# A change to a kernel

A Trainium2 kernel in raw Bass. Each change is traced through the code before it is run; then its result is given, and at the end why.

## The inputs

The reference program's inputs, by name, type and shape:

~~~text
x: float32 [32, 512, 64, 64]
L0_conv_conv1_w: float32 [128, 512]
L0_conv_bn1_g: float32 [128]
L0_conv_bn1_b: float32 [128]
L0_conv_bn1_m: float32 [128]
L0_conv_bn1_v: float32 [128]
L0_conv_q_w: float32 [64, 128]
L0_conv_bnq_g: float32 [64]
L0_conv_bnq_b: float32 [64]
L0_conv_bnq_m: float32 [64]
L0_conv_bnq_v: float32 [64]
L0_conv_k_w: float32 [16, 128]
L0_conv_v_w: float32 [32, 128]
L0_conv_bnv_g: float32 [32]
L0_conv_bnv_b: float32 [32]
L0_conv_bnv_m: float32 [32]
L0_conv_bnv_v: float32 [32]
L0_conv_emb: float32 [16, 15, 15]
L0_conv_bn2_g: float32 [128]
L0_conv_bn2_b: float32 [128]
L0_conv_bn2_m: float32 [128]
L0_conv_bn2_v: float32 [128]
L0_conv_conv3_w: float32 [512, 128]
L0_conv_bn3_g: float32 [512]
L0_conv_bn3_b: float32 [512]
L0_conv_bn3_m: float32 [512]
L0_conv_bn3_v: float32 [512]
~~~

## The kernel

This version passes the check below. Parts that the changes do not touch are left out, as marked.

~~~python
from contextlib import ExitStack
import concourse.bass as bass
from concourse import mybir
F32 = mybir.dt.float32
BF16 = mybir.dt.bfloat16
ALU = mybir.AluOpType
ACT = mybir.ActivationFunctionType
AX_X = mybir.AxisListType.X
P = 128
EPS = 1e-5
GROUPS = 32
R = 15
PAD = (R - 1) // 2
BY, BX = 8, 8
PIX = BY * BX
WY, WX = BY + R - 1, BX + R - 1
WIN = WY * WX
NT = 4
LASTW = WIN - (NT - 1) * P
NPART = 3
SPLIT = [(0, 0), (1, 0), (2, 0), (0, 1), (1, 1), (0, 2)]
CHUNK = 1024
STAT_STEPS = [4, 5, 6, 7, 9, 10, 11, 12]
GN_AFTER = {13: "gmean", 14: "gvar", 15: "bias1"}
ROWS = 2
PARTS = BY // ROWS
POOL_TILES = [1, 2, 4, 6, 8, 10, 12, 13]
EXP_AFTER = 3
SUM_AFTER = 1
VECTOR_PART = 1
WGEN_AT = [0, 3, 6, 9]
def front_order():
    return ["c0", "c1", "q0", "k0", "c2", "q1", "k1", "c3", "q2", "k2", "q3", "k3"]
def lambda_order(with_stats):
    order = []
    for i in range(16):
        if i < 15:
            order += [f"w{i + 1}.{part}" for part in range(PARTS)]
        if with_stats and i in GN_AFTER:
            order.append(GN_AFTER[i])
    return order
LEAD = [f"w0.{part}" for part in range(PARTS)] + ["cl"]
LEAD_AT = {12: 1, 13: 1, 14: 1, 15: 2}
def output_order(with_lead):
    order, lead = [], list(LEAD)
    for n in range(16):
        order.append(f"o{n // 4}.{n % 4}")
        for _ in range(LEAD_AT.get(n, 0) if with_lead else 0):
            order.append(lead.pop(0))
    return order
def lambda_block(nc, x, w1, bn1, wq, bnq, wk, wv, bnv, emb, bn2, w3, bn3, out):
    B, C, H, W = x.shape
    N = H * W
    CT = C // P
    MID = w1.shape[0]
    QC = wq.shape[0]
    DK = wk.shape[0]
    DV = wv.shape[0]
    HEADS = QC // DK
    KV = DV + DK
    NCH = N // CHUNK
    HALF = 512
    NBY, NXB = H // BY, W // BX
    XQ = 2
    NQ = NXB // XQ
    NBLK = NBY * XQ
    UNITS = NQ * NT
    assert MID == P and HEADS * DV == P and DV == 32 and NCH == 4 and CT == 4 and NQ == 4
    XM = (H + 2 * PAD + BY - 1) // BY
    WPAD = W + 2 * PAD
    PT = N // P
    CPG = C // GROUPS
    KC = LASTW + DK
    ECOLS = WX + BX
    EOFF = BX * WY
# ... lines 76 to 78 left out
    with ctx:
        def sb(name, shape, dt=F32):
            return ctx.enter_context(nc.sbuf_tensor(name, shape, dt))
        def sem(name):
            return ctx.enter_context(nc.semaphore(name))
        X = sb("X", [P, NCH, CT, CHUNK])
        region = sb("region", [P, 2 * NBLK * HEADS * PIX])
        Q = sb("Q", [len(SPLIT) * DK, HEADS, N], BF16)
        h2 = sb("h2", [P, N])
        V = sb("V", [P, NT, NXB, NBY * DV])
        vX = sb("vX", [W, BY, XM, DV])
        vD = nc.dram_tensor("v_windows", (WPAD, WY, NBY * DV), F32, kind="Internal").ap()
        vS = sb("vS", [P, PT, DV])
        kS = sb("kS", [P, PT, DK])
        T = sb("T", [P, CHUNK])
        w1T = sb("w1T", [P, CT, MID])
        w1e = sb("w1e", [P, CT, MID])
        w3T = sb("w3T", [P, CT, P])
        wqT = sb("wqT", [P, QC])
        wkvT = sb("wkvT", [P, KV])
        grp = sb("grp", [P, P])
        ident = sb("ident", [P, P])
        qD = nc.dram_tensor("q_parts", (QC, NPART, N), BF16, kind="Internal").ap()
# ... lines 102 to 107 left out
        psc = sb("psc", [P, 8])
        pbi = sb("pbi", [P, 8])
# ... lines 110 to 124 left out
        Wt = region[:, :].rearrange("p (u b n) -> p u b n", u=2, n=HEADS * PIX)
        h1 = region[:, 0:2 * CHUNK].rearrange("p (u n) -> p u n", u=2)
        q0 = region[0:QC, 2 * CHUNK:2 * CHUNK + N // 2].bitcast(BF16)
        q12 = region[QC:2 * QC, 2 * CHUNK:2 * CHUNK + N].bitcast(BF16).rearrange("p (a n) -> p a n", a=2)
        r1 = region[QC:2 * QC, 2 * CHUNK + N:4 * CHUNK + N].rearrange("p (u n) -> p u n", u=2)
        Qv = Q[:, :, :].rearrange("p h (yb yo xb xo) -> p h xb yb yo xo", yo=BY, xb=NXB, xo=BX)
        h2v = h2[:, :].rearrange("p (y x) -> p y x", x=W)
        Vv = V[:, :, :, :].rearrange("p t xb (yb v) -> p t xb yb v", v=DV)
        o = 0
        w1r = region[:, o:o + C]; o += C
        w3r = region[:, o:o + CT * P].rearrange("p (t n) -> p t n", t=CT); o += CT * P
        wqr = region[0:QC, o:o + MID]; o += MID
        wkvr = region[0:KV, o:o + MID]; o += MID
        vbb = region[0:DV, o:o + P]; o += P
        NE = len(SPLIT) * DK
        RR = R * R
# ... lines 141 to 146 left out
        ring = [ctx.enter_context(nc.psum_tensor(f"ring{i}", [P, CHUNK], F32)) for i in range(3)]
        acc = [ctx.enter_context(nc.psum_tensor(f"acc{i}", [P, HALF], F32)) for i in range(2)]
# ... lines 149 to 186 left out
        setup_zero = sem("setup_zero")
        half_relu = sem("half_relu")
        pool_out = sem("pool_out")
        w_by_act = sem("w_by_act")
        w_by_dve = sem("w_by_dve")
        half_done = sem("half_done")
        h2_ready = sem("h2_ready")
        out_ready = sem("out_ready")
        dve_link = sem("dve_link")
        HEAD = 1
        N_VOUT = -(-WY // BY)
        VEC_TILES = [n for n in range(NCH * CT) if n not in POOL_TILES]
        W_ACT = (PARTS - 1) * UNITS + 1
        NPOOL, NVEC = len(POOL_TILES), len(VEC_TILES)
        GN_USES = ["gmean", "gvar", "bias1"]
        FRONT = front_order()
        LAM = lambda_order(True)
        LAM_END = lambda_order(False)
        OUT = output_order(True)
        OUT_END = output_order(False)
        FIRST = len(GN_USES + FRONT + LEAD)
        PER = len(LAM) + len(FRONT) + len(OUT)
        assert PER % 3 == 0
        class Uses:
            def __init__(self, order, start, it):
                self.order, self.it = order, it
                self.at = {name: n for n, (name, _b) in enumerate(order)}
                self.start = start
            def slot(self, name):
                return (self.start + self.at[name]) % 3
            def full(self, name):
                return self.it * (PER // 3) + (self.start + self.at[name]) // 3 + 1
            def before(self, name):
                n = self.at[name] - 3
                return self.order[n] if n >= 0 else None
# ... lines 222 to 242 left out
        def images(order, b):
            return [(name, b) for name in order]
        def uses_before_loop():
            return Uses(images(GN_USES + FRONT + LEAD, 0), 0, 0)
        def uses_in_loop(b):
            order = [(name, b + 1 if name in GN_USES else b) for name in LAM] + images(FRONT, b + 1)
            return Uses(order + [(name, b + 1 if name in LEAD else b) for name in OUT], FIRST, b)
        def uses_after_loop():
            return Uses(images(LAM_END + OUT_END, B - 1), FIRST, B - 1)
        block = ctx.enter_context(nc.Block())
        @block.sync
        def _(sp):
            def load_x(b, j):
                sp.dma_start(X[:, j, :, :], xv[b, :, :, j * CHUNK:(j + 1) * CHUNK]).then_inc(x_in[j], 16)
            def store_q(b, j):
                sp.wait_ge(qparts_ready, b * NCH + j + 1)
                cols = slice(j * CHUNK, (j + 1) * CHUNK)
                sp.dma_start(qD[:, 0, cols], q0[:, cols]).then_inc(q_out, 16)
                sp.dma_start(qD[:, 1:NPART, cols], q12[:, :, cols]).then_inc(q_out, 16)
            def spread(b):
                sp.wait_ge(vx_ready, b * BY + BY)
                for a in range(0, WY, BY):
                    n = min(BY, WY - a)
# ... lines 266 to 273 left out
                row = NBY * DV
                for t in range(NT):
                    n = P if t < NT - 1 else LASTW
                    p0 = 0 if t < NT - 1 else DK
                    src = bass.AP(vD.tensor, t * P * row, [[row, n], [BX * WY * row, NXB], [1, row]])
                    sp.dma_start(V[p0:p0 + n, t, :, :], src).then_inc(v_in, 16)
            def during_lambda(b, last):
                if not last:
                    for j in range(NCH):
                        sp.wait_ge(out_done[j], b * (16 * CT) + HEAD)
                        load_x(b + 1, j)
            def during_output(b):
                for j in range(NCH):
                    for t in range(CT):
                        n = j * CT + t
                        if n in POOL_TILES:
                            sp.wait_ge(pool_out, b * NPOOL + HEAD + POOL_TILES.index(n) + 1)
                        else:
                            sp.wait_ge(out_ready, b * NVEC + VEC_TILES.index(n) + 1)
                        sp.dma_start(ov[b, :, t, j * CHUNK:(j + 1) * CHUNK],
                                     X[:, j, t, :]).then_inc(out_done[j], 16)
            def reload(b, j):
                sp.dma_start(X[:, j, :, :], xv[b, :, :, j * CHUNK:(j + 1) * CHUNK]).then_inc(res_in[j], 16)
            for j in range(NCH):
                sp.sem_inc(out_done[j], HEAD)
# ... lines 299 to 301 left out
            sp.dma_start(wqr, wq).then_inc(setup_in, 16)
            sp.dma_start(wkvr[0:DV, :], wv).then_inc(setup_in, 16)
            sp.dma_start(wkvr[DV:KV, :], wk).then_inc(setup_in, 16)
            for g in range(len(SPLIT)):
                sp.dma_start(emb6[g * DK:(g + 1) * DK, :], emb.rearrange("k a b -> k (a b)")).then_inc(setup_in, 16)
# ... lines 307 to 319 left out
            for x0 in (0, PAD + W):
                for a in range(0, WY, BY):
                    n = min(BY, WY - a)
                    sp.dma_start(vD[x0:x0 + PAD, a:a + n, :],
                                 vX[0:PAD, 0:n, 0:NBY, :].rearrange("x r m v -> x r (m v)")).then_inc(setup_vd, 16)
            sp.wait_ge(setup_vd, 2 * N_VOUT * 16)
            for j in range(NCH):
# ... lines 327 to 342 left out
            for j in range(NCH):
                sp.wait_ge(out_done[j], e * (16 * CT) + HEAD)
                reload(e, j)
            during_output(e)
            for j in range(NCH):
                sp.wait_ge(out_done[j], B * 16 * CT + HEAD)
        N_SETUP_IN = 16 * (5 + len(SPLIT) + 16 + 4 * CT)
        @block.tensor
        def _(pe):
            def take(u, name):
                s = u.slot(name)
                prior = u.before(name)
                if prior:
                    pe.wait_ge(*moved(*prior))
                return ring[s], ring_full[s]
            def gn_product(u, b, name):
                if name == "gmean":
                    pe.wait_ge(stats_ready, b * 2 + 1)
                    dst, full = take(u, name)
                    nc.tensor.matmul(dst[:, 0:CT], grp[:, :], mv[:, :, 0], start=True, stop=True).then_inc(full, 1)
                elif name == "gvar":
                    pe.wait_ge(stats_ready, b * 2 + 2)
                    dst, full = take(u, name)
                    nc.tensor.matmul(dst[:, 0:CT], grp[:, :], gve[:, :], start=True, stop=True).then_inc(full, 1)
                else:
                    pe.wait_ge(w1e_ready, b + 1)
                    dst, full = take(u, name)
                    for c in range(CT):
                        last = nc.tensor.matmul(dst[:, 0:1], w1e[:, c, :], gmean[:, c:c + 1],
                                                start=(c == 0), stop=(c == CT - 1))
                    last.then_inc(full, 1)
            def front(u, b):
                for name in FRONT:
                    kind, j = name[0], int(name[1])
                    if kind == "c":
                        if j == 0:
                            for i in range(NCH):
                                pe.wait_ge(x_in[i], b * 16 + 16)
                        dst, full = take(u, name)
                        for hh in range(CHUNK // HALF):
                            for c in range(CT):
                                last = nc.tensor.matmul(dst[:, hh * HALF:(hh + 1) * HALF], w1e[:, c, :],
                                                        X[:, j, c, hh * HALF:(hh + 1) * HALF],
                                                        start=(c == 0), stop=(c == CT - 1))
                        last.then_inc(full, 1)
                    elif kind == "q":
                        pe.wait_ge(h1_ready, b * NCH + j + 1)
                        dst, full = take(u, name)
                        for hh in range(CHUNK // HALF):
                            last = nc.tensor.matmul(dst[0:QC, hh * HALF:(hh + 1) * HALF], wqT[:, :],
                                                    h1[:, j % 2, hh * HALF:(hh + 1) * HALF], start=True, stop=True)
                        last.then_inc(full, 1)
                    else:
                        dst, full = take(u, name)
                        for i in range(CHUNK // P):
                            last = nc.tensor.matmul(dst[:, i * KV:(i + 1) * KV], h1[:, j % 2, i * P:(i + 1) * P],
                                                    wkvT[:, :], start=True, stop=True)
                        last.then_inc(full, 1)
            def weights(u, i, part):
                q, t = divmod(i, NT)
                dst, full = take(u, f"w{i}.{part}")
                n = HEADS * NBLK
                for k in range(ROWS * BX):
                    yo, xo = part * ROWS + k // BX, k % BX
                    if t < NT - 1:
                        e0 = EOFF + t * P - xo * WY - yo
                        lhsT = Epad[:, e0:e0 + P]
                    else:
                        lhsT = Elast[:, yo * BX + xo, :]
                    last = nc.tensor.matmul(dst[:, k * n:(k + 1) * n], lhsT,
                                            Qv[:, :, XQ * q:XQ * (q + 1), :, yo, xo],
                                            start=(k * n % HALF == 0), stop=True, skip_group_check=True)
                last.then_inc(full, 1)
            def lead(u, b, name):
                if name == "cl":
                    pe.wait_ge(soft_ready, b * NCH + NCH)
                    dst, full = take(u, name)
                    for i in range(PT):
                        last = nc.tensor.matmul(dst[0:DK, 0:DV], kS[:, i, :], vS[:, i, :],
                                                start=(i == 0), stop=(i == PT - 1))
                    last.then_inc(full, 1)
                else:
                    if name == LEAD[0]:
                        pe.wait_ge(q_in, b * (16 * len(SPLIT)) + 16 * len(SPLIT))
                    weights(u, 0, LEAD.index(name))
            def lam(u, b, with_stats):
                pe.wait_ge(whole_sum, b * NVEC + HEAD)
                pe.wait_ge(cl_ready, b + 1)
                pe.wait_ge(v_in, b * (16 * NT) + 16 * NT)
                for i in range(UNITS):
                    q, t = divmod(i, NT)
                    k = P if t < NT - 1 else KC
                    pe.wait_ge(w_by_act, b * W_ACT + (PARTS - 1) * (i + 1) + 1)
                    if i:
                        pe.wait_ge(w_by_dve, b * (UNITS - 1) + i)
                    if i == NT - 1:
                        pe.wait_ge(content_ready, b + 1)
                    for blk in range(NBLK):
                        if i < UNITS - 1 and blk in WGEN_AT:
                            weights(u, i + 1, WGEN_AT.index(blk))
                        xbi, yb = divmod(blk, NBY)
                        if t == 0 and yb == 0:
                            pe.wait_ge(h2_ready, b * NXB + HEAD + max(XQ * (q - 1) + xbi + 1, 0))
                        for h in range(HEADS):
                            last = nc.tensor.matmul(acc[xbi][h * DV:(h + 1) * DV, yb * PIX:(yb + 1) * PIX],
                                                    Vv[0:k, t, XQ * q + xbi, yb, :],
                                                    Wt[0:k, (i + 1) % 2, blk, h * PIX:(h + 1) * PIX],
                                                    start=(t == 0 and yb == 0), stop=(t == NT - 1),
                                                    skip_group_check=True)
                        if yb == NBY - 1:
                            last.then_inc(half_done, 1)
                    if with_stats and i in GN_AFTER:
                        gn_product(u, b + 1, GN_AFTER[i])
            def output(u, b, order):
                pe.wait_ge(h2_ready, b * NXB + HEAD + NXB)
                for name in order:
                    if name in LEAD:
                        lead(u, b + 1, name)
                        continue
                    j, t = (int(a) for a in name[1:].split("."))
                    dst, full = take(u, name)
                    for hh in range(CHUNK // HALF):
                        n0 = j * CHUNK + hh * HALF
                        last = nc.tensor.matmul(dst[:, hh * HALF:(hh + 1) * HALF], w3T[:, t, :],
                                                h2[:, n0:n0 + HALF], start=True, stop=True)
                    last.then_inc(full, 1)
            pe.wait_ge(setup_scaled, 1)
            pe.wait_ge(setup_pool, 3)
            for c in range(CT):
                nc.tensor.matmul(ring[0][:, c * P:(c + 1) * P], w1r[:, c * P:(c + 1) * P], ident[:, :],
                                 start=True, stop=True)
# ... lines 474 to 477 left out
            nc.tensor.matmul(ring[1][:, QC:QC + KV], wkvr, ident[0:KV, 0:KV], start=True, stop=True)
            nc.tensor.matmul(ring[1][:, P:P + DV], vbb, ident[0:DV, 0:DV], start=True, stop=True).then_inc(setup_pe, 1)
            u = uses_before_loop()
            for name in GN_USES:
# ... lines 482 to 492 left out
            output(u, B - 1, OUT_END)
        def move_weights(engine_copy, u, i, part):
            m = P if i % NT < NT - 1 else KC
            n = ROWS * BX
            src = ring[u.slot(f"w{i}.{part}")][0:m, :].rearrange("m (k h b) -> m h b k", k=n, h=HEADS)
            dst = Wt[0:m, (i + 1) % 2, :, :].rearrange("m b (h y k) -> m h b y k", h=HEADS, k=n)[:, :, :, part, :]
            return engine_copy(dst, src)
        @block.scalar
        def _(act):
            def full(u, name):
                act.wait_ge(ring_full[u.slot(name)], u.full(name))
                return ring[u.slot(name)]
            def sqrt_of_var(b):
                act.wait_ge(gvar_ready, b + 1)
                nc.scalar.activation(gsq[:, :], gvar[:, :], ACT.Sqrt).then_inc(sqrt_done, 1)
            def front(u, b):
                for name in FRONT:
                    kind, j = name[0], int(name[1])
                    if kind == "c":
                        if j == 0:
                            act.wait_ge(nb1_ready, b + 1)
                        if j >= 2:
                            act.wait_ge(ring_full[u.slot(f"k{j - 2}")], u.full(f"k{j - 2}"))
                        src = full(u, name)
                        nc.scalar.activation(h1[:, j % 2, :], src[:, :], ACT.Relu, bias=nb1[:, 0:1])\
                            .then_inc(h1_ready, 1)
                    elif kind == "q":
                        src = full(u, name)
                        nc.scalar.activation(q0[:, j * CHUNK:(j + 1) * CHUNK], src[0:QC, :], ACT.Identity,
                                             bias=pbi[0:QC, 2:3]).then_inc(qh_ready, 1)
                    else:
                        act.wait_ge(r1_ready, b * NCH + j + 1)
                        nc.scalar.copy(q12[:, 0, j * CHUNK:(j + 1) * CHUNK], r1[:, j % 2, :]).then_inc(qm_done, 1)
                        if j:
                            softmax_exp(b, j - 1)
                act.wait_ge(vs_ready, b * NCH + NCH)
                for r in range(BY):
                    m0 = 0 if r >= PAD else 1
                    y0 = m0 * BY + r - PAD
                    odd = y0 % 2
                    nc.scalar.copy(vX[:, r, m0:m0 + NBY, :],
                                   vS[W * odd:W * (odd + 1), y0 // 2:PT:BY // 2, :]).then_inc(vx_ready, 1)
                    if r == EXP_AFTER:
                        softmax_exp(b, NCH - 1)
            def softmax_exp(b, j):
                cols = slice(j * (CHUNK // P), (j + 1) * (CHUNK // P))
                act.wait_ge(kmax_done, b * NCH + j + 1)
                nc.scalar.activation(kS[:, cols, :], kS[:, cols, :], ACT.Exp).then_inc(kexp_done, 1)
            def lead(u, name):
                src = full(u, name)
                if name == "cl":
                    nc.scalar.copy(clS[:, :], src[0:DK, 0:DV]).then_inc(cl_ready, 1)
                else:
                    move_weights(nc.scalar.copy, u, 0, LEAD.index(name)).then_inc(w_by_act, 1)
            def lam(u, b, with_stats):
                act.wait_ge(pool_out, b * NPOOL + HEAD)
                def move(i):
                    for part in range(PARTS):
                        if part != VECTOR_PART:
                            full(u, f"w{i}.{part}")
                            move_weights(nc.scalar.copy, u, i, part).then_inc(w_by_act, 1)
                for i in range(UNITS):
                    if i < UNITS - 1:
                        move(i + 1)
                    q, t = divmod(i, NT)
                    if t == NT - 1:
                        for xbi in range(XQ):
                            act.wait_ge(half_done, b * (XQ * UNITS) + XQ * i + xbi + 1)
                            x0 = (q * XQ + xbi) * BX
                            nc.scalar.activation(h2v[:, :, x0:x0 + BX],
                                                 acc[xbi][:, :].rearrange("p (y x) -> p y x", x=BX), ACT.Relu,
                                                 bias=pbi[:, 1:2], scale=psc[:, 1:2]).then_inc(h2_ready, 1)
                    if with_stats and GN_AFTER.get(i) == "gvar":
                        sqrt_of_var(b + 1)
            def output(u, b, order):
                for name in order:
                    if name in LEAD:
                        lead(u, name)
                        continue
                    j, t = (int(a) for a in name[1:].split("."))
                    if j * CT + t in POOL_TILES:
                        i = POOL_TILES.index(j * CT + t)
                        act.wait_ge(half_sum, b * NPOOL + HEAD + i + 1)
                        nc.scalar.activation(h1[:, i % 2, :], h1[:, i % 2, :], ACT.Relu,
                                             bias=bcur[:, t:t + 1]).then_inc(half_relu, 1)
            act.sem_inc(h2_ready, HEAD)
            act.wait_ge(setup_dve, 1)
            nc.scalar.activation(psc[:, :], par[:, 3, :], ACT.Sqrt).then_inc(setup_act, 1)
            sqrt_of_var(0)
            act.wait_ge(setup_vd, 2 * N_VOUT * 16)
            u = uses_before_loop()
            front(u, 0)
            for name in LEAD:
                lead(u, name)
            with act.Fori(0, B - 1) as b:
                u = uses_in_loop(b)
                lam(u, b, True)
                front(u, b + 1)
                output(u, b, OUT)
            u = uses_after_loop()
            lam(u, B - 1, False)
            output(u, B - 1, OUT_END)
        @block.vector
        def _(dve):
            class Chain:
                def __init__(self, base):
                    self.base, self.n = base, 0
                def __call__(self, ins):
                    self.n += 1
                    ins.then_inc(dve_link, 1)
                    dve.wait_ge(dve_link, self.base + self.n)
            def full(u, name):
                dve.wait_ge(ring_full[u.slot(name)], u.full(name))
                return ring[u.slot(name)]
            def stats_part(b, n):
                j, hh = divmod(n, 2)
                if hh == 0:
                    dve.wait_ge(x_in[j], b * 16 + 16)
                for c in range(CT):
                    last = nc.vector.bn_stats(st[:, c, n, :], X[:, j, c, hh * HALF:(hh + 1) * HALF])
                return last
            def newton(chain, v, r, t):
                chain(nc.vector.tensor_tensor(t, r, r, ALU.mult))
                chain(nc.vector.tensor_tensor(t, t, v, ALU.mult))
                chain(nc.vector.tensor_scalar(t, t, -0.5, 1.5, ALU.mult, ALU.add))
                chain(nc.vector.tensor_tensor(r, r, t, ALU.mult))
            def gn_aggregate(chain, b, last):
                chain(last)
                nc.vector.memset(gtmp[:, :], 0.0)
                for c in range(CT):
                    done = nc.vector.bn_aggr(mv[:, c, :], st[:, c, :, :].rearrange("p a s -> p (a s)"))
                done.then_inc(stats_ready, 1)
            def gn_mean(chain, u, b):
                src = full(u, "gmean")
                nc.vector.tensor_copy(gmean[:, :], src[:, 0:CT]).then_inc(gmean_ready, 1)
                dve.wait_ge(gmean_ready, b + 1)
                chain(nc.vector.tensor_tensor(gtmp[:, :], mv[:, :, 0], gmean[:, :], ALU.subtract))
                chain(nc.vector.tensor_tensor(gtmp[:, :], gtmp[:, :], gtmp[:, :], ALU.mult))
                nc.vector.tensor_tensor(gve[:, :], gtmp[:, :], mv[:, :, 1], ALU.add).then_inc(stats_ready, 1)
            def gn_var(chain, u, b):
                src = full(u, "gvar")
                nc.vector.tensor_scalar(gvar[:, :], src[:, 0:CT], EPS, None, ALU.add).then_inc(gvar_ready, 1)
                dve.wait_ge(sqrt_done, b + 1)
                chain(nc.vector.reciprocal(rstd[:, :], gsq[:, :]))
                newton(chain, gvar[:, :], rstd[:, :], gtmp[:, :])
                for c in range(CT):
                    last = nc.vector.tensor_scalar(w1e[:, c, :], w1T[:, c, :], rstd[:, c:c + 1], None, ALU.mult)
                last.then_inc(w1e_ready, 1)
                chain(nc.vector.tensor_tensor(gtmp[:, :], gmean[:, :], rstd[:, :], ALU.mult))
                chain(nc.vector.tensor_tensor(bnew[:, :], pbi[:, 4:8], gtmp[:, :], ALU.subtract))
            def gn_bias(u, b):
                src = full(u, "bias1")
                nc.vector.tensor_tensor(nb1[:, :], pbi[:, 0:1], src[:, 0:1], ALU.subtract).then_inc(nb1_ready, 1)
            def keep_for_output(chain):
                chain(nc.vector.tensor_copy(rcur[:, :], rstd[:, :]))
                chain(nc.vector.tensor_scalar(r1cur[:, :], rstd[:, :], 1.0, None, ALU.add))
                chain(nc.vector.tensor_copy(bcur[:, :], bnew[:, :]))
            def front(chain, u, b):
                for name in FRONT:
                    kind, j = name[0], int(name[1])
                    if kind == "q":
                        src = full(u, name)
                        dve.wait_ge(qh_ready, b * NCH + j + 1)
                        if j >= 2:
                            dve.wait_ge(qparts_ready, b * NCH + j - 1)
                        nc.vector.scalar_tensor_tensor(r1[:, j % 2, :], src[0:QC, :], pbi[0:QC, 2:3],
                                                       q0[:, j * CHUNK:(j + 1) * CHUNK],
                                                       ALU.add, ALU.subtract).then_inc(r1_ready, 1)
                    elif kind == "k":
                        src = full(u, name)
                        n = CHUNK // P
                        kv = src[:, 0:n * KV].rearrange("p (n c) -> p n c", c=KV)
                        chain(nc.vector.tensor_copy(kS[:, j * n:(j + 1) * n, :], kv[:, :, DV:KV]))
                        nc.vector.tensor_tensor(vS[:, j * n:(j + 1) * n, :], kv[:, :, 0:DV],
                                                vbias[:, :].unsqueeze(1).to_broadcast([P, n, DV]),
                                                ALU.add).then_inc(vs_ready, 1)
                        softmax_max(chain, j)
                        if j:
                            softmax_sum(chain, b, j - 1)
            def k_chunk(j):
                n = CHUNK // P
                k, m = kS[:, j * n:(j + 1) * n, :], kst[:, j * n:(j + 1) * n]
                return k, m, m.unsqueeze(2).to_broadcast([P, n, DK])
            def softmax_max(chain, j):
                k, m, spread = k_chunk(j)
                chain(nc.vector.reduce_max(m, k, AX_X))
                nc.vector.tensor_tensor(k, k, spread, ALU.subtract).then_inc(kmax_done, 1)
            def softmax_sum(chain, b, j):
                k, m, spread = k_chunk(j)
                dve.wait_ge(kexp_done, b * NCH + j + 1)
                chain(nc.vector.reduce_sum(m, k, AX_X))
                chain(nc.vector.reciprocal(m, m))
                nc.vector.tensor_tensor(k, k, spread, ALU.mult).then_inc(soft_ready, 1)
            def lam(chain, u, b, with_stats):
                def move(i):
                    full(u, f"w{i}.{VECTOR_PART}")
                    move_weights(nc.vector.tensor_copy, u, i, VECTOR_PART).then_inc(w_by_dve, 1)
                dve.wait_ge(pool_out, b * NPOOL + HEAD)
                for i in range(UNITS):
                    if i < UNITS - 1:
                        move(i + 1)
                    if with_stats and i in STAT_STEPS:
                        n = STAT_STEPS.index(i)
                        last = stats_part(b + 1, n)
                        if n == len(STAT_STEPS) - 1:
                            gn_aggregate(chain, b + 1, last)
                    if with_stats:
                        if GN_AFTER.get(i) == "gmean":
                            gn_mean(chain, u, b + 1)
                        if GN_AFTER.get(i) == "gvar":
                            gn_var(chain, u, b + 1)
                        if GN_AFTER.get(i) == "bias1":
                            gn_bias(u, b + 1)
            def output(chain, u, b, softmax):
                for n in range(NCH * CT):
                    j, t = divmod(n, CT)
                    if t == 0:
                        dve.wait_ge(res_in[j], b * 16 + 16)
                    src = full(u, f"o{j}.{t}")
                    if n in POOL_TILES:
                        i = POOL_TILES.index(n)
                        if i >= 2:
                            dve.wait_ge(pool_out, b * NPOOL + HEAD + i - 1)
                        nc.vector.scalar_tensor_tensor(h1[:, i % 2, :], X[:, j, t, :], rcur[:, t:t + 1],
                                                       src[:, :], ALU.mult, ALU.add).then_inc(half_sum, 1)
                    else:
                        i = VEC_TILES.index(n)
                        if i:
                            dve.wait_ge(out_ready, b * NVEC + i)
                        nc.vector.scalar_tensor_tensor(T[:, :], X[:, j, t, :], r1cur[:, t:t + 1], src[:, :],
                                                       ALU.mult, ALU.add).then_inc(whole_sum, 1)
                        dve.wait_ge(whole_sum, b * NVEC + HEAD + i + 1)
                        nc.vector.scalar_tensor_tensor(X[:, j, t, :], T[:, :], bcur[:, t:t + 1], X[:, j, t, :],
                                                       ALU.add, ALU.max).then_inc(out_ready, 1)
                    if softmax and n == SUM_AFTER:
                        softmax_sum(chain, b + 1, NCH - 1)
                dve.wait_ge(out_ready, b * NVEC + NVEC)
                dve.wait_ge(half_relu, b * NPOOL + NPOOL)
            dve.sem_inc(whole_sum, HEAD)
            dve.sem_inc(half_sum, HEAD)
            chain = Chain(0)
            nc.vector.memset(vX[:, :, :, :], 0.0).then_inc(setup_zero, 1)
            chain(nc.vector.memset(Epad[:, :], 0.0))
            chain(nc.vector.memset(Elast[:, :, :], 0.0))
            dve.wait_ge(setup_in, N_SETUP_IN)
            g, be, m, v = (par[:, a, :] for a in range(4))
            nc.vector.tensor_scalar(v, v, EPS, None, ALU.add).then_inc(setup_dve, 1)
            dve.wait_ge(setup_act, 1)
            chain(nc.vector.reciprocal(g8[:, 0, :], psc[:, :]))
            newton(chain, v, g8[:, 0, :], g8[:, 1, :])
# ... lines 743 to 749 left out
            chain(nc.vector.tensor_scalar(wkvr[0:DV, :], wkvr[0:DV, :], psc[0:DV, 3:4], None, ALU.mult))
            nc.vector.tensor_copy(vbb, pbi[0:DV, 3:4].to_broadcast([DV, P])).then_inc(setup_scaled, 1)
            chain(nc.vector.tensor_copy(epart[0], emb6))
            chain(nc.vector.tensor_tensor(eres, emb6, epart[0], ALU.subtract))
            nc.vector.tensor_copy(epart[1], eres).then_inc(setup_parts, 1)
            dve.wait_ge(setup_parts, 1)
            nc.vector.tensor_tensor(epart[2], eres, epart[1], ALU.subtract).then_inc(setup_parts, 2)
            dve.wait_ge(setup_pe, 1)
            nc.vector.tensor_copy(w1T[:, :, :].rearrange("p c n -> p (c n)"), ring[0][:, 0:HALF])
            nc.vector.tensor_copy(w3T[:, :, :].rearrange("p c n -> p (c n)"), ring[0][:, HALF:2 * HALF])
            nc.vector.tensor_copy(wqT[:, :], ring[1][:, 0:QC])
            nc.vector.tensor_copy(wkvT[:, :], ring[1][:, QC:QC + KV])
            chain(nc.vector.tensor_copy(vbias[:, :], ring[1][:, P:P + DV]))
            dve.wait_ge(setup_edma, 16 * len(SPLIT))
            chain(nc.vector.tensor_copy(Epad[:, EOFF:EOFF + R * WY].rearrange("p (b a) -> p b a", a=WY)[:, :, 0:R],
                                        Esel.rearrange("p (a b) -> p b a", a=R)))
            dve.wait_ge(setup_pool, 4)
            for yo in range(BY):
                for xo in range(BX):
# ... lines 769 to 773 left out
                last = stats_part(0, n)
            gn_aggregate(chain, 0, last)
            gn_mean(chain, u, 0)
            gn_var(chain, u, 0)
            gn_bias(u, 0)
            keep_for_output(chain)
            front(chain, u, 0)
            softmax_sum(chain, 0, NCH - 1)
            pre = chain.n
            LOOP_LINKS = 29
            with dve.Fori(0, B - 1) as b:
                chain = Chain(b * LOOP_LINKS + pre)
                u = uses_in_loop(b)
                lam(chain, u, b, True)
                front(chain, u, b + 1)
                output(chain, u, b, True)
                keep_for_output(chain)
                assert chain.n == LOOP_LINKS, chain.n
            chain = Chain((B - 1) * LOOP_LINKS + pre)
            u = uses_after_loop()
            lam(chain, u, B - 1, False)
            output(chain, u, B - 1, False)
        @block.gpsimd
        def _(pool):
            nc.gpsimd.memset(par[:, :, :], 1.0).then_inc(setup_pool, 1)
            nc.gpsimd.memset(ident[:, :], 0.0).then_inc(setup_pool, 1)
            pool.wait_ge(setup_pool, 2)
            nc.gpsimd.affine_select(out=ident[:, :], in_=ident[:, :], compare_op=ALU.not_equal, fill=1.0, base=0,
                                    pattern=[[-1, P]], channel_multiplier=1).then_inc(setup_pool, 1)
            nc.gpsimd.memset(dlt, 0.0).then_inc(setup_gp, 1)
            n = 1
            for g in range(NPART):
                pool.wait_ge(setup_gp, n)
                nc.gpsimd.affine_select(out=dlt, in_=dlt, compare_op=ALU.not_equal, fill=1.0, base=-g * DK,
                                        pattern=[[-1, DK]], channel_multiplier=1).then_inc(setup_gp, 1)
                n += 1
            nc.gpsimd.memset(grp[:, :], 1.0 / CPG).then_inc(setup_gp, 1)
            nc.gpsimd.memset(zeros[:, :], 0.0).then_inc(setup_gp, 1)
            n += 2
            gv = grp[:, :].rearrange("p (a c) -> p a c", c=CPG)
            pool.wait_ge(setup_gp, n)
            nc.gpsimd.affine_select(out=gv, in_=gv, compare_op=ALU.is_ge, fill=0.0, base=0,
                                    pattern=[[-CPG, P // CPG], [0, CPG]], channel_multiplier=1).then_inc(setup_gp, 1)
            n += 1
            pool.wait_ge(setup_gp, n)
            nc.gpsimd.affine_select(out=gv, in_=gv, compare_op=ALU.is_ge, fill=0.0, base=CPG - 1,
                                    pattern=[[CPG, P // CPG], [0, CPG]], channel_multiplier=-1).then_inc(setup_pool, 1)
            def split_q(b, outputs, after_content):
                pool.wait_ge(pool_out, outputs * NPOOL + HEAD)
                if after_content:
                    pool.wait_ge(content_ready, b)
                for j in range(NCH):
                    cols = slice(j * CHUNK, (j + 1) * CHUNK)
                    pool.wait_ge(qm_done, b * NCH + j + 1)
                    nc.gpsimd.tensor_tensor(q12[:, 1, cols], r1[:, j % 2, :], q12[:, 0, cols], ALU.subtract)\
                        .then_inc(qparts_ready, 1)
            def output(b, splits):
                pool.wait_ge(qparts_ready, splits * NCH)
                for i, n in enumerate(POOL_TILES):
                    j, t = divmod(n, CT)
                    pool.wait_ge(half_relu, b * NPOOL + i + 1)
                    nc.gpsimd.tensor_tensor(X[:, j, t, :], X[:, j, t, :], h1[:, i % 2, :], ALU.add)\
                        .then_inc(pool_out, 1)
            def content(b):
                pool.wait_ge(cl_ready, b + 1)
                spread, none = (a[:, :].unsqueeze(1).to_broadcast([DK, NXB * NBY, DV]) for a in (clS, zeros))
                nc.gpsimd.tensor_tensor(V[0:DK, NT - 1, :, :].rearrange("k xb (yb v) -> k (xb yb) v", v=DV),
                                        spread, none, ALU.add).then_inc(content_ready, 1)
            pool.sem_inc(pool_out, HEAD)
            split_q(0, 0, False)
            pool.wait_ge(qparts_ready, NCH)
            content(0)
            with pool.Fori(0, B - 1) as b:
                split_q(b + 1, b, True)
                output(b, b + 2)
                pool.wait_ge(pool_out, b * NPOOL + NPOOL + HEAD)
                content(b + 1)
            output(B - 1, B)
_IN = ["x"] + ["L0_conv_" + n for n in (
    "conv1_w bn1_g bn1_b bn1_m bn1_v q_w bnq_g bnq_b bnq_m bnq_v k_w v_w bnv_g bnv_b bnv_m bnv_v emb "
    "bn2_g bn2_b bn2_m bn2_v conv3_w bn3_g bn3_b bn3_m bn3_v").split()]
def kernel(**inputs):
# ... lines 856 to 860 left out
    for name in _IN:
        a = np.ascontiguousarray(inputs[name])
        arrays[name + "_dram"] = a
        ap[name.replace("L0_conv_", "")] = nc.dram_tensor(name + "_dram", a.shape, mybir.dt.from_np(a.dtype),
                                                          kind="ExternalInput").ap()
    out = nc.dram_tensor("out_dram", inputs["x"].shape, F32, kind="ExternalOutput").ap()
# ... lines 867 to 872 left out
~~~

## The check

Each version is built for the chip and then run in the instruction-level simulator with its race detector on. The run must end, and the outputs must be finite and agree with the reference within bounds. A version can fail by a data race, a semaphore race, a deadlock, NaN or inf, wrong values, a read of memory that it has not written, or a refusal by the build. The simulator fills memory that was never written with NaN and refuses most reads of bytes that still belong to an earlier tile. The race detector takes semaphore waits and drains, with what follows from them, as order. Queue order serves between TensorE's matmuls and transposes, except in the row-tile case below; on another engine it does not order a compute instruction's write after an earlier compute instruction's read, whatever the distance. It also counts as data races, when nothing orders them, two engines on one PSUM bank and 32-partition quadrant, reads included; two matmuls from different row tiles of one tiling mode into one bank and quadrant; and two Pool instructions in which different Q7 cores both read or both write the same 16 partitions, the cores being counted from each operand's start partition. A wait on an engine's compute instruction covers its earlier compute instructions. Most reads of SBUF or PSUM bytes last written under another tensor's name are refused, padding included.

## Change 1, to the kernel above

~~~diff
--- before.py
+++ after.py
@@ -28,7 +28,7 @@
 EXP_AFTER = 3
 SUM_AFTER = 1
 VECTOR_PART = 1
-WGEN_AT = [0, 3, 6, 9]
+WGEN_AT = [0, 1, 1, 1]
 def front_order():
     return ["c0", "c1", "q0", "k0", "c2", "q1", "k1", "c3", "q2", "k2", "q3", "k3"]
 def lambda_order(with_stats):
@@ -65,6 +65,9 @@
     NQ = NXB // XQ
     NBLK = NBY * XQ
     UNITS = NQ * NT
+    COLS = 4
+    GROUPED = NBLK // COLS
+    assert COLS * DV == P and GROUPED * HEADS * PIX == 2 * HALF
     assert MID == P and HEADS * DV == P and DV == 32 and NCH == 4 and CT == 4 and NQ == 4
     XM = (H + 2 * PAD + BY - 1) // BY
     WPAD = W + 2 * PAD
@@ -85,12 +88,12 @@
         region = sb("region", [P, 2 * NBLK * HEADS * PIX])
         Q = sb("Q", [len(SPLIT) * DK, HEADS, N], BF16)
         h2 = sb("h2", [P, N])
+        sums = sb("sums", [P, 2, HEADS, GROUPED, PIX])
+        hD = nc.dram_tensor("lambda_sums", (NQ, COLS, DV, HEADS, GROUPED * PIX), F32, kind="Internal").ap()
         V = sb("V", [P, NT, NXB, NBY * DV])
         vX = sb("vX", [W, BY, XM, DV])
         vD = nc.dram_tensor("v_windows", (WPAD, WY, NBY * DV), F32, kind="Internal").ap()
-        vS = sb("vS", [P, PT, DV])
         kS = sb("kS", [P, PT, DK])
-        T = sb("T", [P, CHUNK])
         w1T = sb("w1T", [P, CT, MID])
         w1e = sb("w1e", [P, CT, MID])
         w3T = sb("w3T", [P, CT, P])
@@ -128,7 +131,10 @@
         q12 = region[QC:2 * QC, 2 * CHUNK:2 * CHUNK + N].bitcast(BF16).rearrange("p (a n) -> p a n", a=2)
         r1 = region[QC:2 * QC, 2 * CHUNK + N:4 * CHUNK + N].rearrange("p (u n) -> p u n", u=2)
         Qv = Q[:, :, :].rearrange("p h (yb yo xb xo) -> p h xb yb yo xo", yo=BY, xb=NXB, xo=BX)
-        h2v = h2[:, :].rearrange("p (y x) -> p y x", x=W)
+        T = sums[:, 0, :, :, :].rearrange("p h i n -> p (h i n)")
+        vS = sums[:, 1, :, :, :].rearrange("p h i n -> p (h i n)").rearrange("p (n c) -> p n c", c=DV)
+        h2v = h2[:, :].rearrange("p (xb yb yo xo) -> p yb yo xb xo", xb=NXB, yb=NBY, yo=BY)
+        h2g = h2[:, :].rearrange("p (q c n) -> p q c n", q=NQ, c=COLS)
         Vv = V[:, :, :, :].rearrange("p t xb (yb v) -> p t xb yb v", v=DV)
         o = 0
         w1r = region[:, o:o + C]; o += C
@@ -190,6 +196,9 @@
         w_by_act = sem("w_by_act")
         w_by_dve = sem("w_by_dve")
         half_done = sem("half_done")
+        sums_out = [sem(f"sums_out{i}") for i in range(2)]
+        h_stored = [sem(f"h_stored{i}") for i in range(2)]
+        h_in = sem("h_in")
         h2_ready = sem("h2_ready")
         out_ready = sem("out_ready")
         dve_link = sem("dve_link")
@@ -277,11 +286,24 @@
                     p0 = 0 if t < NT - 1 else DK
                     src = bass.AP(vD.tensor, t * P * row, [[row, n], [BX * WY * row, NXB], [1, row]])
                     sp.dma_start(V[p0:p0 + n, t, :, :], src).then_inc(v_in, 16)
+            def read_sums(b, q):
+                sp.wait_ge(h_stored[q % 2], b * (8 * NQ) + 16 * (q // 2 + 1))
+                for h in range(HEADS):
+                    sp.dma_start(h2g[h * DV:(h + 1) * DV, q, :, :],
+                                 hD[q, :, :, h, :].rearrange("c v n -> v c n")).then_inc(h_in, 16)
             def during_lambda(b, last):
                 if not last:
                     for j in range(NCH):
                         sp.wait_ge(out_done[j], b * (16 * CT) + HEAD)
                         load_x(b + 1, j)
+                for q in range(NQ):
+                    for i in range(2):
+                        sp.wait_ge(sums_out[i], b * NQ + HEAD + q + 1)
+                    sp.dma_start(hD[q].rearrange("c v h n -> (c v) (h n)"),
+                                 sums[:, q % 2, :, :, :].rearrange("p h i n -> p (h i n)")).then_inc(h_stored[q % 2], 16)
+                    if q:
+                        read_sums(b, q - 1)
+                read_sums(b, NQ - 1)
             def during_output(b):
                 for j in range(NCH):
                     for t in range(CT):
@@ -437,24 +459,28 @@
                         pe.wait_ge(w_by_dve, b * (UNITS - 1) + i)
                     if i == NT - 1:
                         pe.wait_ge(content_ready, b + 1)
-                    for blk in range(NBLK):
-                        if i < UNITS - 1 and blk in WGEN_AT:
-                            weights(u, i + 1, WGEN_AT.index(blk))
-                        xbi, yb = divmod(blk, NBY)
-                        if t == 0 and yb == 0:
-                            pe.wait_ge(h2_ready, b * NXB + HEAD + max(XQ * (q - 1) + xbi + 1, 0))
-                        for h in range(HEADS):
-                            last = nc.tensor.matmul(acc[xbi][h * DV:(h + 1) * DV, yb * PIX:(yb + 1) * PIX],
+                    for g in range(GROUPED):
+                        if i < UNITS - 1:
+                            for part in range(PARTS):
+                                if WGEN_AT[part] == g:
+                                    weights(u, i + 1, part)
+                        bank, half = divmod(g, 2)
+                        if t == 0 and half == 0:
+                            pe.wait_ge(sums_out[bank], b * NQ + HEAD + q)
+                        for c in range(COLS):
+                            xbi, yb = divmod(c * GROUPED + g, NBY)
+                            last = nc.tensor.matmul(acc[bank][c * DV:(c + 1) * DV, half * HEADS * PIX:
+                                                              (half + 1) * HEADS * PIX],
                                                     Vv[0:k, t, XQ * q + xbi, yb, :],
-                                                    Wt[0:k, (i + 1) % 2, blk, h * PIX:(h + 1) * PIX],
-                                                    start=(t == 0 and yb == 0), stop=(t == NT - 1),
+                                                    Wt[0:k, (i + 1) % 2, c * GROUPED + g, :],
+                                                    start=(t == 0 and half == 0), stop=(t == NT - 1),
                                                     skip_group_check=True)
-                        if yb == NBY - 1:
+                        if half == 1:
                             last.then_inc(half_done, 1)
                     if with_stats and i in GN_AFTER:
                         gn_product(u, b + 1, GN_AFTER[i])
             def output(u, b, order):
-                pe.wait_ge(h2_ready, b * NXB + HEAD + NXB)
+                pe.wait_ge(h2_ready, b * NCH + NCH)
                 for name in order:
                     if name in LEAD:
                         lead(u, b + 1, name)
@@ -462,9 +488,9 @@
                     j, t = (int(a) for a in name[1:].split("."))
                     dst, full = take(u, name)
                     for hh in range(CHUNK // HALF):
-                        n0 = j * CHUNK + hh * HALF
+                        yb = (j * CHUNK + hh * HALF) // (BY * W)
                         last = nc.tensor.matmul(dst[:, hh * HALF:(hh + 1) * HALF], w3T[:, t, :],
-                                                h2[:, n0:n0 + HALF], start=True, stop=True)
+                                                h2v[:, yb, :, :, :], start=True, stop=True)
                     last.then_inc(full, 1)
             pe.wait_ge(setup_scaled, 1)
             pe.wait_ge(setup_pool, 3)
@@ -497,6 +523,9 @@
             src = ring[u.slot(f"w{i}.{part}")][0:m, :].rearrange("m (k h b) -> m h b k", k=n, h=HEADS)
             dst = Wt[0:m, (i + 1) % 2, :, :].rearrange("m b (h y k) -> m h b y k", h=HEADS, k=n)[:, :, :, part, :]
             return engine_copy(dst, src)
+        def move_sums(engine_copy, q, bank):
+            src = acc[bank][:, :].rearrange("p (i h n) -> p h i n", i=2, h=HEADS)
+            return engine_copy(sums[:, q % 2, :, 2 * bank:2 * bank + 2, :], src)
         @block.scalar
         def _(act):
             def full(u, name):
@@ -505,7 +534,12 @@
             def sqrt_of_var(b):
                 act.wait_ge(gvar_ready, b + 1)
                 nc.scalar.activation(gsq[:, :], gvar[:, :], ACT.Sqrt).then_inc(sqrt_done, 1)
-            def front(u, b):
+            def bn2_relu(b, j):
+                if j == 0:
+                    act.wait_ge(h_in, b * (16 * HEADS * NQ) + 16 * HEADS * NQ)
+                part = h2[:, j * CHUNK:(j + 1) * CHUNK]
+                nc.scalar.activation(part, part, ACT.Relu, bias=pbi[:, 1:2], scale=psc[:, 1:2]).then_inc(h2_ready, 1)
+            def front(u, b, with_h2):
                 for name in FRONT:
                     kind, j = name[0], int(name[1])
                     if kind == "c":
@@ -525,6 +559,8 @@
                         nc.scalar.copy(q12[:, 0, j * CHUNK:(j + 1) * CHUNK], r1[:, j % 2, :]).then_inc(qm_done, 1)
                         if j:
                             softmax_exp(b, j - 1)
+                        if with_h2:
+                            bn2_relu(b - 1, j)
                 act.wait_ge(vs_ready, b * NCH + NCH)
                 for r in range(BY):
                     m0 = 0 if r >= PAD else 1
@@ -556,12 +592,8 @@
                         move(i + 1)
                     q, t = divmod(i, NT)
                     if t == NT - 1:
-                        for xbi in range(XQ):
-                            act.wait_ge(half_done, b * (XQ * UNITS) + XQ * i + xbi + 1)
-                            x0 = (q * XQ + xbi) * BX
-                            nc.scalar.activation(h2v[:, :, x0:x0 + BX],
-                                                 acc[xbi][:, :].rearrange("p (y x) -> p y x", x=BX), ACT.Relu,
-                                                 bias=pbi[:, 1:2], scale=psc[:, 1:2]).then_inc(h2_ready, 1)
+                        act.wait_ge(half_done, b * (2 * UNITS) + 2 * i + 1)
+                        move_sums(nc.scalar.copy, q, 0).then_inc(sums_out[0], 1)
                     if with_stats and GN_AFTER.get(i) == "gvar":
                         sqrt_of_var(b + 1)
             def output(u, b, order):
@@ -575,22 +607,24 @@
                         act.wait_ge(half_sum, b * NPOOL + HEAD + i + 1)
                         nc.scalar.activation(h1[:, i % 2, :], h1[:, i % 2, :], ACT.Relu,
                                              bias=bcur[:, t:t + 1]).then_inc(half_relu, 1)
-            act.sem_inc(h2_ready, HEAD)
+            act.sem_inc(sums_out[0], HEAD)
             act.wait_ge(setup_dve, 1)
             nc.scalar.activation(psc[:, :], par[:, 3, :], ACT.Sqrt).then_inc(setup_act, 1)
             sqrt_of_var(0)
             act.wait_ge(setup_vd, 2 * N_VOUT * 16)
             u = uses_before_loop()
-            front(u, 0)
+            front(u, 0, False)
             for name in LEAD:
                 lead(u, name)
             with act.Fori(0, B - 1) as b:
                 u = uses_in_loop(b)
                 lam(u, b, True)
-                front(u, b + 1)
+                front(u, b + 1, True)
                 output(u, b, OUT)
             u = uses_after_loop()
             lam(u, B - 1, False)
+            for j in range(NCH):
+                bn2_relu(B - 1, j)
             output(u, B - 1, OUT_END)
         @block.vector
         def _(dve):
@@ -647,7 +681,7 @@
                 chain(nc.vector.tensor_copy(rcur[:, :], rstd[:, :]))
                 chain(nc.vector.tensor_scalar(r1cur[:, :], rstd[:, :], 1.0, None, ALU.add))
                 chain(nc.vector.tensor_copy(bcur[:, :], bnew[:, :]))
-            def front(chain, u, b):
+            def front(chain, u, b, with_h2):
                 for name in FRONT:
                     kind, j = name[0], int(name[1])
                     if kind == "q":
@@ -660,6 +694,8 @@
                                                        ALU.add, ALU.subtract).then_inc(r1_ready, 1)
                     elif kind == "k":
                         src = full(u, name)
+                        if j == 0 and with_h2:
+                            dve.wait_ge(h_stored[1], b * (8 * NQ))
                         n = CHUNK // P
                         kv = src[:, 0:n * KV].rearrange("p (n c) -> p n c", c=KV)
                         chain(nc.vector.tensor_copy(kS[:, j * n:(j + 1) * n, :], kv[:, :, DV:KV]))
@@ -691,6 +727,10 @@
                 for i in range(UNITS):
                     if i < UNITS - 1:
                         move(i + 1)
+                    q, t = divmod(i, NT)
+                    if t == NT - 1:
+                        dve.wait_ge(half_done, b * (2 * UNITS) + 2 * i + 2)
+                        move_sums(nc.vector.tensor_copy, q, 1).then_inc(sums_out[1], 1)
                     if with_stats and i in STAT_STEPS:
                         n = STAT_STEPS.index(i)
                         last = stats_part(b + 1, n)
@@ -730,6 +770,7 @@
                 dve.wait_ge(half_relu, b * NPOOL + NPOOL)
             dve.sem_inc(whole_sum, HEAD)
             dve.sem_inc(half_sum, HEAD)
+            dve.sem_inc(sums_out[1], HEAD)
             chain = Chain(0)
             nc.vector.memset(vX[:, :, :, :], 0.0).then_inc(setup_zero, 1)
             chain(nc.vector.memset(Epad[:, :], 0.0))
@@ -777,7 +818,7 @@
             gn_var(chain, u, 0)
             gn_bias(u, 0)
             keep_for_output(chain)
-            front(chain, u, 0)
+            front(chain, u, 0, False)
             softmax_sum(chain, 0, NCH - 1)
             pre = chain.n
             LOOP_LINKS = 29
@@ -785,7 +826,7 @@
                 chain = Chain(b * LOOP_LINKS + pre)
                 u = uses_in_loop(b)
                 lam(chain, u, b, True)
-                front(chain, u, b + 1)
+                front(chain, u, b + 1, True)
                 output(chain, u, b, True)
                 keep_for_output(chain)
                 assert chain.n == LOOP_LINKS, chain.n
~~~

### Trace

1. The hunks, in order.
 - `WGEN_AT = [0, 1, 1, 1]` is now indexed by part and gives the group g before which a part is generated.
 - `COLS = 4` and `GROUPED = NBLK // COLS` are added.
 - `sums` (SBUF) and `hD` (DRAM) are added; separate `vS` and `T` go.
 - `T = sums[:,0]`, `vS = sums[:,1]`, and new views `h2v`, `h2g`.
 - Semaphores `sums_out[2]`, `h_stored[2]`, `h_in`.
 - SP gains `read_sums` and a store loop in `during_lambda`.
 - PE `lam` is regrouped to four column tiles; PE `output` reads `h2v`.
 - `move_sums` is added. ACT copies bank 0 and gains `bn2_relu`; DVE copies bank 1.
 - DVE `front` gains a wait on `h_stored[1]`; HEAD increments move to `sums_out`.

2. Sizes. W = 64, N = 4096, NBY = NXB = 8, NBLK = 16, UNITS = 16, HEADS = 4, PIX = 64, GROUPED = 4. `sums` takes 2*4*4*64*4 = 8192 bytes per partition. The removed `T` (4096) and `vS` (32*32*4 = 4096) took the same, so SBUF does not grow.

3. PE `lam`. For g = 0..3, `bank, half = divmod(g, 2)`; c runs over output partitions 0, 32, 64, 96, and each matmul writes 256 columns at `half*256`. Does the start flag spoil a partial sum? At t = 0 only half 0 starts, clearing the bank's bits in its own quadrant. Half 1 then finds clear bits and overwrites, and t = 1..3 accumulate. The Trainium skill's PSUM page gives this clearing per bank and quadrant. The rows all begin at 0, so the four are column tiles of one row tile, which may share a bank on disjoint partitions. Each group is sound.

4. Weight generation against the ring. In unit i, part 0 is made before g = 0, and parts 1, 2, 3 before g = 1. Part 3 needs part 0's slot moved out. ACT does `move(i + 1)` at the top of trip i, ahead of its `half_done` wait, and DVE likewise moves part 1 first. At i = 3 neither engine holds back the ring while PE waits, so no cycle arises. The order of uses (parts 0..3, then `gmean` after 13, and so on) is still the one in `lambda_order`.

5. `half_done` counts. Two increments per unit; bank 0 is complete at `b*32 + 2*i + 1`, bank 1 at `+2`. For i = 3 these are 7 and 8, and for i = 15, 31 and 32. PE increments at g = 1 and g = 3 only, so the counts match.

6. Accumulator reuse. PE at t = 0, half 0 waits `sums_out[bank] >= b*NQ + HEAD + q`. For q = 0, b = 0 the value 1 comes from `sem_inc(sums_out[..], HEAD)`; for q = 1 it needs 2, reached by the copy at i = 3. ACT and PE therefore never meet on bank 0, nor DVE and PE on bank 1.

7. The contents of `h2`. Block `c*GROUPED + g` = xbi*8 + yb lands at `sums[c*32 + v, q%2, h, g, n]`; the store writes `hD[q, c, v, h, (g n)]`; the read puts it at partition h*32+v, column q*1024 + c*256 + g*64 + n. That is (xb yb yo xo). `h2v[:, yb]` is walked yo, xb, xo, which is raster order for 512 pixels, and `yb = n0 // 512`. Values agree.

8. The aliases. Could T still be read when ACT first writes `sums[:, 0]` at i = 3? DVE waits `out_ready >= b*NVEC + NVEC` before leaving `output`, then increments `w_by_dve`, which PE awaits before unit 1, and ACT awaits PE's `half_done`. Ordered. For vS at i = 7: PE's `cl` matmuls read it, ACT's vX copies precede `cl_ready`, and PE waits `cl_ready`; both writers wait on PE. Ordered.

9. Reuse of `sums` within one `lam`. Four quarters share two slots, `q % 2`, so q = 2 rewrites the slot of q = 0. The reader of q = 0 is SP's DMA: `sp.dma_start(hD[q]..., sums[:, q % 2, ...]).then_inc(h_stored[q % 2], 16)`, issued once both `sums_out` reach HEAD + 1. What makes the writer at i = 11 wait for that DMA to finish reading?
 ACT's lines are `act.wait_ge(half_done, b * (2 * UNITS) + 2 * i + 1)` and `move_sums(nc.scalar.copy, q, 0)`. DVE's are the wait for `+ 2` and `move_sums(nc.vector.tensor_copy, q, 1)`. Neither names `h_stored`.

10. An indirect path is sought. `half_done` comes from PE, which in units 4..11 waits on `w_by_act`, `w_by_dve`, `sums_out` and ring moves. All are incremented by ACT and DVE; `content_ready` and `v_in` are already met by unit 3. DVE also waits `x_in[j]` in `stats_part`, but those loads are issued in `during_lambda` ahead of the store loop, and a DMA issued earlier says nothing of a later one. `h_stored[0]` is awaited by SP in `read_sums(b, 0)`, after the q = 1 store. SP's subsequent increments in this `lam` are `h_in` and `h_stored`. `h_in` is awaited by ACT only in `bn2_relu`, and `h_stored[1]` by DVE only in `front`, both after `lam`. Hence nothing orders the q = 0 store's read of `sums[:, 0]` before the q = 2 copies into the same bytes. The same holds for q = 1 against q = 3 in slot 1. The left-out lines of `moved` concern ring slots; `h_stored` is a new name and the diff shows every use of it.
 About eight units of work lie between, so the timing would usually be kind. The check, however, takes semaphore waits as order, and the ordering that the Trainium skill's DMA page gives a kernel author after a DMA is its completion semaphore.

11. The other end of the slots. `front` for image b+1 waits `h_stored[1] >= (b+1)*32`, which covers both slot 1 stores before vS is written. T is next written in `output`, after PE's `h2_ready`, hence after `h_in`, hence after both slot 0 stores. These edges are closed, in contrast to step 9.

12. Semaphore counts on SP. `read_sums` waits `b*32 + 16*(q//2 + 1)`. The q = 2 store is issued after `read_sums(b, 0)` has awaited `h_stored[0]`, so two stores never share that semaphore in flight. `h_in` totals 16*4*4 per image, as `bn2_relu` expects. No semaphore race appears here.

13. Weighing. Addresses, counts, legality and progress hold. The one fault is the missing wait between the store of a quarter's sums and the copies two quarters later, present in every image whatever the schedule. The forecast is a data race on `sums`, between SP's DMA read and the ACT or DVE write at i = 11, repeated in slot 1 at i = 15.

Verdict before the run: it fails with a data race (chance of passing: 4 in 100).

### Result

The version failed with a data race.

~~~text
RaceCondition: Single-core race (core 0)
WRITE(sums) without proper synchronization with prior op READ(sums) that updates h_stored0 to 16, but this WRITE only waited on h_stored0 >= 0. The prior op is SDMA packets on HWDGE queue of SP (qSPDynamicHW) engines 0,1,2,3,4,5,6,7,8,9,10,11,12,13,14,15 (#84 on engine 0).
Prior Instruction I-188 :  SP DMACopy wait:S[sums_out1]>=R[SP_tmp_184] out=[dt.float32@lambda_sums_set:[[1024, 128], [1, 1024]]] in=[dt.float32@sums_set:[[2048, 128], [1, 1024]]] queue=qSPDynamicHW mode=Copy oob_is_err=True cce_op=AluOpType.bypass single_packet=False ant_dge_precooked=True  update:S[h_stored0]+=16
Current Instruction I-4034 : ACT TensorCopy wait:S[half_done]>=R[Activation_tmp_4027] out=[dt.float32@sums_set:[[2048, 128], [256, 4], [1, 128]]] in=[dt.float32@acc0_set:[[512, 128], [64, 4], [256, 2], [1, 64]]]  update:S[sums_out0]++1
~~~

## Trying a fix

Step 9, with step 10, found it. The prior read, I-188 on SP, is a slot 0 store of `sums` that raises `h_stored0` to 16; the current write, ACT's I-4034, waited only on `half_done`. ACT and DVE each need the store's count before reusing a slot.

~~~diff
--- before.py
+++ after.py
@@ -594,4 +594,6 @@
                     if t == NT - 1:
                         act.wait_ge(half_done, b * (2 * UNITS) + 2 * i + 1)
+                        if q >= 2:
+                            act.wait_ge(h_stored[q % 2], b * (8 * NQ) + 16 * (q // 2))
                         move_sums(nc.scalar.copy, q, 0).then_inc(sums_out[0], 1)
                     if with_stats and GN_AFTER.get(i) == "gvar":
@@ -731,4 +733,6 @@
                     if t == NT - 1:
                         dve.wait_ge(half_done, b * (2 * UNITS) + 2 * i + 2)
+                        if q >= 2:
+                            dve.wait_ge(h_stored[q % 2], b * (8 * NQ) + 16 * (q // 2))
                         move_sums(nc.vector.tensor_copy, q, 1).then_inc(sums_out[1], 1)
                     if with_stats and i in STAT_STEPS:
~~~

Each slot takes 32 per image, so `b * 32 + 16` names exactly the store of quarter q - 2, in both slots and on both writers. That store needs only the copies of q - 2, so no cycle forms. The next increment of the same semaphore follows both new waits through `sums_out`, so no semaphore race is added. What remains is a later fault that the early stop hid, perhaps around the left-out SP loop. Chance of passing: 85 in 100.

The patched version passed the check.

In that checker the run confirms that the patched version is free of races and agrees with the reference; it was not run on a chip. Neither hunk was tested alone. The patch cures the fault and keeps the change, giving up only the overlap of a late store with the copy two quarters on. "needs only the copies of q - 2" is false: in every image but the last SP first passes its `out_done` waits, met by SP's own `HEAD` increment in image 0 and by earlier output stores after that, and the store of quarter 1 also comes after SP's wait for quarter 0's copies. None of these needs a copy of quarter q or later. The SP loop that calls `during_lambda` is left out, so for SP's earlier waits the absence of a cycle rests on the passing run.

## Why change 1 failed

The deciding rule comes from the checker, which takes semaphore waits as order, and from the Trainium skill's DMA page: a DMA's full semaphore count shows it finished, and here neither writer waits, directly or through other waits, for anything that shows the store finished. Before the change no DMA stood here: ACT wrote `h2v` straight from `acc`, and PE's wait on `h2_ready` guarded the accumulators. The hazard is real on a chip: nothing there holds the bytes, though about eight units may give the store time to finish (not run).

The trace in hindsight. Steps 9 and 10 decided it: the first found slot reuse with no `h_stored` wait, the second closed the indirect paths. The message confirms ACT's write in slot 0; DVE's copies and slot 1 are not named, but the patched version guards them too. Recounted: 7 and 8 at i = 3, 31 and 32 at i = 15, 8192 bytes for `sums`, 256 per image for `h_in`. The patched version differs only by these waits, so its pass bears out, in that checker, the closings of steps 3 to 8, 11 and 12. Step 10 set `moved` aside and did not need it.

To carry over. When a change stages results through a two-slot buffer that a DMA empties, check that every engine writing a slot again is ordered, by waits and drains with what follows from them, after the DMA that last read it; a wait, direct or through other waits, for that DMA's full completion count does it. A wait on that count by the DMA's issuer protects the slot from another engine's writes only if that engine in turn waits on something ordered after it.
